# A change to a kernel

A Trainium2 kernel in Tile. Each change is traced through the code before it is run; then its result is given, and at the end why.

## The inputs

The reference program's inputs, by name, type and shape:

~~~text
x: float32 [12500, 256]
src: int32 [200000]
dst: int32 [200000]
edge_weight: float32 [200000]
L0_gnn_W: float32 [2, 4, 256, 32]
L0_gnn_b: float32 [2, 4, 32]
L0_gnn_att: float32 [1, 4, 64]
L0_gnn_scale: float32 [2, 4, 32]
L0_gnn_offset: float32 [2, 4, 32]
L1_gnn_W_msg: float32 [512, 256]
L1_gnn_b_msg: float32 [256]
L1_gnn_W_upd: float32 [512, 256]
L1_gnn_b_upd: float32 [256]
L1_gnn_gamma: float32 [256]
L1_gnn_beta: float32 [256]
~~~

## The kernel

This version passes the check below. Parts that the changes do not touch are left out, as marked.

~~~python
from collections import defaultdict, deque
from contextlib import ExitStack
import concourse.bass as bass
import concourse.tile as tile
from concourse import mybir
from concourse._compat import with_exitstack
import concourse._compat as _compat
def _warn_once_fixed(msg, *args, **kwargs):
    kwargs.pop("level", None)
_compat.warn_once_per_call_stack = _warn_once_fixed
_compat.log.warn_once_per_call_stack = _warn_once_fixed
FT = mybir.dt.float32
FR = mybir.dt.float32r
BF = mybir.dt.bfloat16
I32 = mybir.dt.int32
AF = mybir.ActivationFunctionType
OP = mybir.AluOpType
AX = mybir.AxisListType
P = 128
D = 256
HD = 128
H = 4
GT = 14
NR = 16
RW = 4
MW = HD + H + 2
CAPR = 608
CROWS = (120, 120, 120, 120, 128)
TG = 8
BIG = 4096.0
MAGIC = 1.5 * 2.0 ** 23
GC = 9
# ... lines 33 to 61 left out
def kernel_body(
# ... lines 63 to 69 left out
    b0: bass.AP,
# ... lines 71 to 80 left out
):
    nc = tc.nc
    N = x.shape[0]
    E = src.shape[0]
    NB = -(-N // P)
    NT = -(-E // P)
    GE = GT * P
    NG = -(-E // GE)
    ROWS = NB * P
    ntile = [min(GT, NT - g * GT) for g in range(NG)]
    def nrows(t):
        return min(P, E - t * P)
# ... lines 93 to 96 left out
    consts = ctx.enter_context(tc.tile_pool(name="consts", bufs=1))
    dram = ctx.enter_context(tc.tile_pool(name="dram", bufs=1, space=bass.MemoryType.DRAM))
    NBX = NB + 1
    GR = P * NR // RW
    log = dram.tile([NB * CAPR + (NG + 1) * GR, RW * MW], FT, name="log")
    reld = dram.tile([NG, P * NR], BF, name="reld")
# ... lines 103 to 105 left out
    def bcast_row(ap1d, n):
        return ap1d.rearrange("(o n) -> o n", o=1).to_broadcast([P, n])
    srcf = consts.tile([P, NT], FT, name="srcf")
    rel = consts.tile([P, NT], FT, name="rel")
    srci = srcf.bitcast(I32)
    basei = consts.tile([1, NG], I32, name="basei")
    baseB = consts.tile([P, NG], FT, name="baseB")
    baseP = consts.tile([P, NG], FT, name="baseP")
    dcol = consts.tile([P, NG], FT, name="dcol")
# ... lines 115 to 118 left out
    iotac = consts.tile([P, P], FT, name="iotac")
# ... lines 120 to 123 left out
    pos = consts.tile([NBX, 1], FT, name="pos")
    mx = consts.tile([NBX, 1], FT, name="mx")
    over = consts.tile([NBX, 1], FT, name="over")
    nc.gpsimd.iota(dpj, pattern=[[-1, P]], base=0, channel_multiplier=1,
                   allow_small_or_imprecise_dtypes=True)
    nc.gpsimd.iota(iotac, pattern=[[1, P]], base=0, channel_multiplier=0,
                   allow_small_or_imprecise_dtypes=True)
    nc.gpsimd.iota(pcol, pattern=[[0, 1]], base=0, channel_multiplier=1,
                   allow_small_or_imprecise_dtypes=True)
    nc.vector.memset(ones, 1.0)
# ... lines 134 to 140 stand in the diff
    b0b = consts.tile([P, D], FT, name="b0b")
    atb = consts.tile([P, 2, H, 32], FT, name="atb")
    scb = consts.tile([P, D], FT, name="scb")
    ofb = consts.tile([P, D], FT, name="ofb")
    mvs = consts.tile([P, NB, 2], FT, name="mvs")
    rsd = consts.tile([P, NB], FT, name="rsd")
    nmr = consts.tile([P, NB], FT, name="nmr")
    def load_l0_consts():
        w0v = w0.rearrange("o h (c p) k -> p c (o h) k", p=P)
        for c in range(2):
            nc.scalar.dma_start(w0s[:, c], w0v[:, c])
        nc.scalar.dma_start(b0b, bcast_row(b0.rearrange("o h k -> (o h k)"), D))
        for o in range(2):
            nc.scalar.dma_start(atb[:, o], att[0:1, :, o * 32:(o + 1) * 32].to_broadcast([P, H, 32]))
# ... lines 155 to 159 left out
    with ExitStack() as l0:
        dcp = l0.enter_context(tc.tile_pool(name="dcp", bufs=1))
        meta = l0.enter_context(tc.tile_pool(name="meta", bufs=2))
        xin = l0.enter_context(tc.tile_pool(name="xin", bufs=4))
        feat = l0.enter_context(tc.tile_pool(name="feat", bufs=2))
        srt = l0.enter_context(tc.tile_pool(name="srt", bufs=2))
        msgp = l0.enter_context(tc.tile_pool(name="msgp", bufs=3))
        ps = l0.enter_context(tc.tile_pool(name="ps0", bufs=2, space=bass.MemoryType.PSUM))
        iotaw = dcp.tile([P, GR], FT, name="iotaw")
# ... lines 169 to 175 stand in the diff
        onesb = dcp.tile([P, 1], BF, name="onesb")
        less = dcp.tile([P, P], FT, name="less")
        less4 = dcp.tile([P, P], FT, name="less4")
# ... lines 179 to 184 stand in the diff
        capc = dcp.tile([P, 1], FT, name="capc")
        mid = dcp.tile([NBX, 1], FT, name="mid")
        GZ = NG // 2
        nc.gpsimd.iota(iotaw, pattern=[[1, RW], [RW, P]], base=0, channel_multiplier=0,
                       allow_small_or_imprecise_dtypes=True)
        nc.gpsimd.iota(roww, pattern=[[1, RW]], base=0, channel_multiplier=RW,
                       allow_small_or_imprecise_dtypes=True)
        nc.vector.tensor_single_scalar(lessb, dpj, 0.0, op=OP.is_lt)
        nc.vector.tensor_single_scalar(less, dpj, 0.0, op=OP.is_lt)
        nc.vector.tensor_single_scalar(less4, less, float(RW), op=OP.mult)
        nc.vector.tensor_copy(identb, ident)
        nc.vector.tensor_single_scalar(identk, ident, BIG, op=OP.mult)
        nc.vector.tensor_single_scalar(step, dpj, -1.0, op=OP.is_equal)
        nc.vector.tensor_tensor(step, ident, step, op=OP.subtract)
# ... lines 199 to 209 stand in the diff
        brow = dcp.tile([1, NG], I32, name="brow")
        bf = dcp.tile([1, NG], FT, name="bf")
        topc = dcp.tile([1, NG], FT, name="topc")
        nc.gpsimd.iota(topc, pattern=[[P, NG]], base=0, channel_multiplier=0,
                       allow_small_or_imprecise_dtypes=True)
        if NG > 1:
            nc.sync.dma_start(
                brow[:, 0:NG - 1],
                dst[0:(NG - 1) * GE].rearrange("(o g e) -> o g e", o=1, e=GE)[:, :, 0])
        nc.vector.memset(bf, 0.0)
        if NG > 2:
            nc.vector.tensor_scalar(bf[:, 1:NG - 1], brow[:, 1:NG - 1], float(N - P), None, op0=OP.min)
            nc.vector.tensor_tensor(bf[:, 1:NG - 1], bf[:, 1:NG - 1], topc[:, 1:NG - 1], op=OP.min)
# ... lines 223 to 229 stand in the diff
            return t0, nt, min(nt, E // P - t0)
        def meta_load(c):
            t0, nt, full = meta_span(c)
            raw[c] = []
            for i, ap in enumerate((src, dst, ew)):
                r = meta.tile([P, P], ap.dtype, name=f"mr{i}", bufs=1)
                if full < nt:
                    nc.vector.memset(r[:nt], 0)
                if full:
                    nc.sync.dma_start(r[:full], ap[t0 * P:(t0 + full) * P].rearrange("(r q) -> r q", q=P))
                if full < nt:
                    nc.sync.dma_start(r[full:nt, :E % P],
                                      ap[(t0 + full) * P:E].rearrange("(o q) -> o q", o=1))
                raw[c].append(r)
        def meta_tasks(c):
            t0, nt, full = meta_span(c)
            st = {}
            def pad():
                blk[c] = meta.tile([P, TC], BF, name="blk")
                em[c] = meta.tile([P, 5, TC], BF, name="em")
                if nt < TC:
                    nc.vector.memset(blk[c], -1.0)
                    nc.vector.memset(em[c], 0.0)
            def column(i):
                def f():
                    v = r = raw[c][i]
                    if i < 2:
                        v = meta.tile([P, P], FT, name=f"mf{i}", bufs=1)
                        nc.vector.tensor_copy(v[:nt], r[:nt])
                    st["pt"] = ps.tile([P, 512], FT, name="tp")
                    nc.tensor.transpose(st["pt"][:, :nt], v[:nt], ident[:nt, :nt])
                    if i == 2:
                        st["adj"] = meta.tile([P, TC], FT, name="adj", bufs=1)
                    to = (srcf[:, t0:t0 + nt], rel[:, t0:t0 + nt], None if i < 2 else st["adj"][:, :nt])[i]
                    nc.scalar.copy(to, st["pt"][:, :nt])
                return f
            def block():
                s = meta.tile([P, TC], I32, name="mi", bufs=1)
                nc.vector.tensor_copy(s[:, :nt], srcf[:, t0:t0 + nt])
                nc.vector.tensor_single_scalar(s[:, :nt], s[:, :nt], 7, op=OP.logical_shift_right)
                nc.vector.tensor_copy(blk[c][:, :nt], s[:, :nt])
                st["s"] = s
            def place():
                nc.vector.scalar_tensor_tensor(em[c][:, 1, :nt], st["s"][:, :nt], -float(P), srcf[:, t0:t0 + nt],
                                               op0=OP.mult, op1=OP.add)
                if full < nt:
                    nc.vector.memset(blk[c][E % P:, full:nt], -1.0)
            def high():
                nc.scalar.copy(em[c][:, 2, :nt], st["adj"][:, :nt])
            def rest():
                nc.vector.tensor_tensor(st["adj"][:, :nt], st["adj"][:, :nt], em[c][:, 2, :nt], op=OP.subtract)
            def mid():
# ... lines 282 to 296 stand in the diff
        def load_group(g):
            if g < NG:
                b = base_reg(g) if g else 0
                xw[g] = xin.tile([P, D], FT, name="xw")
                nc.sync.dma_start(xw[g], x[bass.ds(b, P), :])
            if g < NB:
                xb[g] = xin.tile([P, D], FT, name="xb")
                n = min(P, N - g * P)
                if n < P:
                    nc.vector.memset(xb[g], 0.0)
                nc.sync.dma_start(xb[g][:n], x[g * P:g * P + n, :])
        def feat_tasks(g):
            ww, bb = g < NG, g < NB
            o0, o1 = (0 if bb else 1), (2 if ww else 1)
            lo, hi = o0 * HD, o1 * HD
# ... lines 312 to 316 left out
            def transposes():
                tp = ps.tile([P, 512], FT, name="tp")
                if ww:
                    for c in range(2):
                        nc.tensor.transpose(tp[:, c * P:(c + 1) * P], xw[g][:, c * P:(c + 1) * P], ident)
                if bb:
                    for c in range(2):
                        nc.tensor.transpose(tp[:, (2 + c) * P:(3 + c) * P], xb[g][:, c * P:(c + 1) * P], ident)
                st["tp"] = tp
            def keep():
                xT = feat.tile([P, 4, P], FT, name="xT")
                a, z = (0 if ww else 2), (4 if bb else 2)
                nc.scalar.copy(xT[:, a:z].rearrange("p c q -> p (c q)"), st["tp"][:, a * P:z * P])
# ... lines 330 to 333 left out
            def project():
                fp = bank[g][:, 0:D] if ww else ps.tile([P, 512], FT, name="fs")[:, 0:D]
                for o in range(o0, o1):
                    for c in range(2):
                        nc.tensor.matmul(
                            fp[:, o * HD:(o + 1) * HD], st["xT"][:, (2 + c) if o == 0 else c, :],
# ... lines 340 to 342 left out
            def bias():
# ... lines 344 to 351 left out
            def mean_sum():
                st["m"] = feat.tile([P, 2 * H], FT, name="m")
                nc.vector.tensor_reduce(st["m"][:, o0 * H:o1 * H], heads(st["R"]), AX.X, OP.add)
            def att_sum():
                st["a"] = feat.tile([P, 2 * H], FT, name="a")
                nc.vector.tensor_reduce(st["a"][:, o0 * H:o1 * H], heads(st["tm"]), AX.X, OP.add)
            def centre():
                st["F"] = F3[g] = feat.tile([P, D + H], FT, name="F", bufs=4)
                m = st["m"][:, o0 * H:o1 * H]
                nc.vector.scalar_tensor_tensor(
                    heads(st["F"]), m[:, :, None].to_broadcast([P, (o1 - o0) * H, 32]), -1.0 / 32, heads(st["R"]),
# ... lines 363 to 369 left out
            def square():
                st["q"] = feat.tile([P, HD], FT, name="q")
                nc.scalar.activation(st["q"], st["F"][:, 0:HD], AF.Square)
            def var():
                st["v"] = feat.tile([P, H], FT, name="v")
                nc.vector.tensor_reduce(st["v"], st["q"].rearrange("p (h k) -> p h k", h=H), AX.X, OP.add)
            def root():
                nc.scalar.activation(st["v"], st["v"], AF.Sqrt, bias=epsh, scale=1.0 / 32)
            def rstd():
                nc.vector.reciprocal(st["v"], st["v"])
            def norm():
                c = st["F"][:, 0:HD].rearrange("p (h k) -> p h k", h=H)
                nc.vector.tensor_tensor(c, c, st["v"][:, :, None].to_broadcast([P, H, 32]), op=OP.mult)
            def scale():
                c = st["F"][:, 0:HD]
                nc.vector.tensor_tensor(c, c, scb[:, 0:HD], op=OP.mult)
            def put():
                nc.vector.tensor_tensor(st["y"][:, 0:HD], st["y"][:, 0:HD], st["F"][:, 0:HD], op=OP.add)
# ... lines 388 to 391 left out
            return ((2, transposes), (4, keep), (6, project), (7, bias), (7, k(offsets)), (8, relu),
                    (9, att_mult), (9, mean_sum), (10, att_sum), (10, centre), (11, w(leaky_n)), (11, k(leaky_s)),
                    (11, k(square)), (12, k(var)), (13, k(root)),
                    (14, k(rstd)), (14, k(norm)), (15, k(scale)), (15, k(put)), (17, k(out_y)))
        scatters, zeros = [], []
        zero = dcp.tile([P, RW * MW], FT, name="zero")
        nc.vector.memset(zero, 0.0)
        def zero_rows(r, n):
            ins = nc.sync.dma_start(log[r:r + n, :], zero[:n]).ins
            tc.declare_no_dep(ins, group="log", reason="other rows")
# ... lines 402 to 404 left out
        def sort_tasks(g):
            c, j = divmod(g, GC)
            tl = slice(j * GT, (j + 1) * GT)
            st = {}
            CH = [(0, 5), (5, 5), (10, 4)]
            def small(name, w=1, dt=FT, bufs=2, p=NBX):
                st[name] = srt.tile([p, w], dt, name=name, bufs=bufs)
                return st[name]
            def widen():
                st["bx"] = srt.tile([P, GT, NBX], BF, name="bx")
                nc.scalar.copy(st["bx"], blk[c][:, tl, None].to_broadcast([P, GT, NBX]))
            def hot():
                st["A"] = srt.tile([P, GT, NBX], BF, name="A", bufs=3)
                nc.vector.tensor_tensor(st["A"], iotab, st["bx"], op=OP.is_equal)
            def halves():
                A = st["A"]
                C = srt.tile([P, 7, NBX], BF, name="C")
# ... lines 422 to 446 stand in the diff
                nc.tensor.matmul(st["sm"][:NBX, 1:2], less[:NBX, :NBX], r, start=True, stop=True)
                for i, v in enumerate(st["C"]):
                    nc.tensor.matmul(st["V"], lessb, v, start=(i == 0), stop=False)
                nc.tensor.matmul(st["V"], r.to_broadcast([NBX, P]), less4[:NBX, :NBX],
# ... lines 451 to 465 stand in the diff
                nc.vector.tensor_scalar(small("Z", GR), iotaw[:NBX], st["b0"], None, op0=OP.is_ge)
            def place_mm(i):
                def f():
                    a, n = CH[i]
                    wp = st["w", i] = ps.tile([P, 512], FT, name="wp")
                    o = wp[:, :n * NBX]
                    for k, v in enumerate(("vh", "vl")):
                        nc.tensor.matmul(o, identb, st[v][:, None, :].to_broadcast([P, n, NBX]),
                                         start=(k == 0), stop=False)
                    nc.tensor.matmul(o, identk, st["A"][:, a:a + n],
                                     start=False, stop=True)
                return f
            def steps():
                nc.tensor.matmul(st["sm"][:NBX, 2:3], step[:NBX, :NBX], st["dl"], start=True, stop=True)
            def steps_keep():
                nc.scalar.copy(small("ds"), st["sm"][:NBX, 2:3])
            def target():
                for k in range(RW):
                    nc.tensor.matmul(st["sm"][:, 4 + k:5 + k],
                                     st["Z"][:, k * P:(k + 1) * P], st["ds"],
                                     start=True, stop=True)
            def index():
                nc.vector.tensor_tensor(small("ix", RW, I32, bufs=4, p=P), st["sm"][:, 4:4 + RW], roww, op=OP.add)
            def place_max(i):
                def f():
                    a, n = CH[i]
                    if i == 0:
                        small("sl", GT, p=P)
                    w = st.pop(("w", i))
                    for k in range(n):
                        nc.scalar.activation(small("junk", NBX, BF, p=P), w[:, k * NBX:(k + 1) * NBX], AF.Relu,
                                             bias=nbig, accum_out=st["sl"][:, a + k:a + k + 1])
# ... lines 498 to 549 stand in the diff
                def f():
                    r0, n = 3 * i, min(3, NR - 3 * i)
                    nc.scalar.copy(st["m"][:, r0:r0 + n, 0:HD + H],
                                   st.pop(("mp", i))[:, :n * (HD + H)].rearrange("p (r w) -> p r w", r=n))
                return f
            def scatter(k):
                def f():
                    ins = nc.gpsimd.indirect_dma_start(
                        out=log[:, :], out_offset=bass.IndirectOffsetOnAxis(ap=st["ix"][:, k:k + 1], axis=0),
                        in_=st["m"][:, k * RW:(k + 1) * RW].rearrange("p r w -> p (r w)"), in_offset=None).ins
                    tc.declare_no_dep(ins, group="log", reason="no two rows are the same")
                    tc.declare_no_dep(ins, group="zero", reason="other rows")
                    tc.add_to_no_dep_group("log", ins)
                    scatters.append(ins)
# ... lines 564 to 578 stand in the diff
        load_l0_consts()
        load_group(1)
        load_norm_consts()
# ... lines 582 to 589 stand in the diff
        nc.vector.tensor_scalar(baseP, baseB, pcol, None, op0=OP.add)
# ... lines 591 to 596 stand in the diff
            if g > 1:
                work[t0 - 10].append(lambda g=g: load_group(g))
            if g < NG:
                for t, f in sort_tasks(g):
                    work[t0 + t].append(f)
            for t, f in feat_tasks(g):
                if f is not None:
                    work[t0 + t].append(f)
        for c in range(1, -(-NG // GC)):
            t0 = TG * GC * c
            work[t0 - 34].append(lambda c=c: meta_load(c))
            for k, f in enumerate(meta_tasks(c)):
                work[t0 - 22 + 2 * k].append(f)
# ... lines 610 to 615 left out
        lim = dcp.tile([P, 1], FT, name="lim")
        bad2 = dcp.tile([P, 1], FT, name="bad2")
        nc.vector.tensor_scalar(lim[:NBX], pcol[:NBX], NB - 0.5, 1.0e9, op0=OP.is_gt, op1=OP.mult)
        nc.vector.tensor_single_scalar(lim[:NBX], lim[:NBX], float(CAPR), op=OP.add)
        nc.vector.tensor_tensor(over, pos, lim[:NBX], op=OP.is_gt)
        nc.vector.tensor_scalar(lim[:NBX], pcol[:NBX], NB - 1.5, float(CAPR - CROWS[-1]),
                                op0=OP.is_lt, op1=OP.mult)
        nc.vector.tensor_tensor(bad2[:NBX], pos, lim[:NBX], op=OP.is_lt)
        nc.vector.tensor_tensor(over, over, bad2[:NBX], op=OP.add)
        nc.vector.tensor_scalar(lim[:NBX], pcol[:NBX], NB - 1.5, 1.0e9, op0=OP.is_gt, op1=OP.mult)
# ... lines 626 to 631 stand in the diff
    bmb = late.tile([P, D], FT, name="bmb")
    wms = late.tile([P, 4, D], FT, name="wms")
    wmc = late.tile([P, 2, D], FT, name="wmc")
    xin = ctx.enter_context(tc.tile_pool(name="xin1", bufs=8))
    wk = ctx.enter_context(tc.tile_pool(name="wk", bufs=2))
    nc.scalar.dma_start(wms, wm.rearrange("(c p) n -> p c n", p=P))
    nc.scalar.dma_start(bmb, bcast_row(bm, D))
    xw = {}
    Q = {}
# ... lines 641 to 647 left out
    def prep(g, ps, b1, b2=1):
        st = {}
        c = [slice(0, P), slice(P, D)]
        def transposes():
            tp = ps.tile([P, D], FT, name="tp", bufs=b1)
            for i in range(2):
                nc.tensor.transpose(tp[:, c[i]], xw[g][:, c[i]], ident)
            st["tp"] = tp
        def keep():
            xT = wk.tile([P, D], FT, name="xT", bufs=4)
            nc.scalar.copy(xT, st["tp"])
            Q[g] = {"xT": xT}
        def mm0():
            st["qp"] = ps.tile([P, D], FT, name="qm", bufs=b2)
# ... lines 662 to 664 left out
        def bias():
            st["qf"] = wk.tile([P, D], FT, name="qf", bufs=1)
            nc.vector.tensor_tensor(st["qf"], st["qp"], bmb, op=OP.add)
        def high():
            st["qh"] = wk.tile([P, D], FR, name="qh", bufs=3)
            nc.vector.tensor_copy(st["qh"], st["qf"])
        def low():
            ql = wk.tile([P, D], FR, name="ql", bufs=3)
            nc.vector.tensor_tensor(ql, st["qf"], st["qh"].bitcast(FT), op=OP.subtract)
            Q[g]["hl"] = (st["qh"], ql)
        def add(work, s):
# ... lines 676 to 679 left out
            work.add(s + 4, bias)
            work.add(s + 5, high, low)
        return add
    with ExitStack() as bar:
        lgp = bar.enter_context(tc.tile_pool(name="lgp", bufs=12))
        bw = bar.enter_context(tc.tile_pool(name="bw", bufs=2))
        ps = bar.enter_context(tc.tile_pool(name="ps1", bufs=2, space=bass.MemoryType.PSUM))
        iotap = ps.tile([P, P], FT, name="iotap", bufs=1)
        nc.vector.tensor_copy(iotap, iotac)
# ... lines 689 to 698 left out
        NK = len(CROWS)
        lg, oh2, sums = {}, {}, {}
        def log_load(b, k):
            r, n = b * CAPR + sum(CROWS[:k]), CROWS[k]
            lg[b, k] = lgp.tile([P, 2, RW, MW], FT, name="lg")
            ins = nc.sync.dma_start(lg[b, k][:n, 0].rearrange("p r w -> p (r w)"), log[r:r + n, :]).ins
            if b == 0:
                for p in scatters[-32:]:
                    tc.add_manual_dep(ins, p.name, sync_dep, reason="all rows are in the log")
        def log_hot(b, k):
            t, n = lg[b, k], CROWS[k]
            e = nc.vector if k == NK - 1 else nc.gpsimd
            e.tensor_tensor(t[:n, 1, :, 0:HD].rearrange("p r (h k) -> p r h k", h=H),
                            t[:n, 0, :, 0:HD].rearrange("p r (h k) -> p r h k", h=H),
                            t[:n, 0, :, HD:HD + H, None].to_broadcast([n, RW, H, 32]), op=OP.mult)
            o = oh2[b, k] = lgp.tile([P, RW, P], FT, name="o2", bufs=4)
            for r in range(RW):
                nc.vector.tensor_scalar(o[:n, r], iotap[:n], t[:n, 0, r, MW - 2:MW - 1], t[:n, 0, r, MW - 1:MW],
                                        op0=OP.is_equal, op1=OP.mult)
        def log_sum(b, k):
            t, o, n = lg.pop((b, k)), oh2.pop((b, k)), CROWS[k]
            if k == 0:
                sums[b] = ps.tile([P, D], FT, name="sum", bufs=2)
            for r in range(RW):
                nc.tensor.matmul(sums[b], o[:n, r], t[:n, :, r, 0:HD],
                                 start=(k == 0 and r == 0), stop=(k == NK - 1 and r == RW - 1))
        def log_keep(b):
# ... lines 726 to 728 left out
            nc.scalar.copy(S[q][:, i], sums.pop(b))
        bs = {}
        def heads_a(q):
            b, n = spans[q]
            A = bw.tile([P, BB, HD], FT, name="A")
            nc.vector.tensor_tensor(A[:, :n].rearrange("p b (h k) -> p b h k", h=H),
                                    S[q][:, :n, 0:HD].rearrange("p b (h k) -> p b h k", h=H),
                                    atts[:, b:b + n, :, None].to_broadcast([P, n, H, 32]), op=OP.mult)
            nc.vector.tensor_tensor(A[:, :n], A[:, :n], S[q][:, :n, HD:D], op=OP.add)
            bs[q] = {"A": A}
        def heads_s(q):
            b, n = spans[q]
            bs[q]["Q"] = S.pop(q)[:, :, 0:HD]
            nc.scalar.activation(bs[q]["Q"][:, :n], bs[q]["A"][:, :n], AF.Square)
        def heads_b(q):
            b, n = spans[q]
            v = bw.tile([P, BB * H], FT, name="v")
            nc.vector.tensor_reduce(v[:, :n * H].rearrange("p (b h) -> p b h", h=H),
                                    bs[q]["Q"][:, :n].rearrange("p b (h k) -> p b h k", h=H), AX.X, OP.add)
            bs[q]["v"] = v
        def heads_r(q):
            b, n = spans[q]
            v = bs[q]["v"]
            nc.scalar.activation(v[:, :n * H], v[:, :n * H], AF.Sqrt, bias=epsh, scale=1.0 / 32)
        def heads_c(q):
# ... lines 754 to 757 left out
            nc.vector.tensor_tensor(A3, A3, v[:, :n * H, None].to_broadcast([P, n * H, 32]), op=OP.mult)
        def heads_d(q):
# ... lines 760 to 762 left out
            e.tensor_tensor(A[:, :n], A[:, :n], scb[:, None, HD:D].to_broadcast([P, n, HD]), op=OP.mult)
            y = ys[q][:, :n, HD:D]
# ... lines 765 to 772 left out
        def root(q):
            b, n = spans[q]
            nc.scalar.activation(rsd[:, b:b + n], mvs[:, b:b + n, 1], AF.Sqrt, bias=epsn, scale=1.0)
# ... lines 776 to 783 left out
        def proj_t(b):
            q, i, n = owner[b]
            pps[b] = ps.tile([P, D], FT, name="tp")
            for c in range(2):
                nc.tensor.transpose(pps[b][:, c * P:(c + 1) * P], ys[q][:, i, c * P:(c + 1) * P], ident)
        def proj_k(b):
            xTs[b] = bw.tile([P, D], FT, name="xT", bufs=4)
            nc.scalar.copy(xTs[b], pps.pop(b))
        def proj_m(b):
            pps[b] = ps.tile([P, D], FT, name="qm", bufs=3)
# ... lines 794 to 796 left out
        def proj_s(b):
            t = bw.tile([P, D], FT, name="pt", bufs=6)
            nc.scalar.activation(t, pps.pop(b), AF.Copy, scale=rsd[:, b:b + 1])
            nc.scalar.dma_start(pd[b * P:(b + 1) * P, :], t)
        def store_x1(b):
            q, i, n = owner[b]
            t = bw.tile([P, D], FT, name="x1b", bufs=4)
            nc.scalar.activation(t, ys[q][:, i], AF.Identity, bias=nmr[:, b:b + 1], scale=rsd[:, b:b + 1])
# ... lines 805 to 810 left out
        def centre_proj():
            cs = ps.tile([P, D], FT, name="tp")
# ... lines 813 to 828 left out
        for q, (b, n) in enumerate(spans):
            t0 = (b + n) * NK + 3
            for d, f in ((0, heads_a), (1, heads_s), (2, heads_b), (3, heads_r), (4, heads_c), (5, heads_d),
                         (8, stats), (9, root), (10, rstd), (10, offset)):
                work[t0 + d].append(lambda q=q, f=f: f(q))
            work[b * NK].append(lambda q=q: load_y(q))
            for i in range(n):
                for d, f in ((8, proj_t), (9, proj_k), (11, proj_m), (13, proj_s), (13, store_x1)):
                    work[t0 + d + (NK - 1) * i].append(lambda b=b, i=i, f=f: f(b + i))
            tend = max(tend, t0 + 13 + (NK - 1) * (n - 1))
        early = Side()
        for g in range(min(2, NG)):
            early.add(tend - 30 + g, lambda g=g: load_group(g))
            prep(g, ps, 2, 3)(early, tend - 10 + 4 * g)
        if NG > 2:
# ... lines 844 to 859 left out
    with ExitStack() as l1:
        fin = l1.enter_context(tc.tile_pool(name="fin", bufs=2))
        gat = l1.enter_context(tc.tile_pool(name="gat", bufs=8))
        oh = l1.enter_context(tc.tile_pool(name="oh1", bufs=3))
        ps = l1.enter_context(tc.tile_pool(name="ps2", bufs=2, space=bass.MemoryType.PSUM))
        def finish(g):
            st = {}
            c = [slice(0, P), slice(P, D)]
            def total():
                aggs[g] = fin.tile([P, D], FT, name="ag")
                nc.scalar.copy(aggs[g], agg.pop(g))
            def shift():
                if g + 1 < NG:
                    se = fin.tile([P, P], FT, name="se")
                    nc.vector.tensor_scalar(se, dpj, dcol[:, g:g + 1], None, op0=OP.is_equal)
                    Q[g]["se"] = se
            def transposes():
                tp = ps.tile([P, D], FT, name="tp", bufs=1)
                for i in range(2):
                    nc.tensor.transpose(tp[:, c[i]], aggs[g][:, c[i]], ident)
                st["tp"] = tp
            def keep():
                st["aT"] = fin.tile([P, D], FT, name="aT")
                nc.scalar.copy(st["aT"], st["tp"])
            def upd(i):
                def f():
                    if i == 0:
                        st["up"] = ps.tile([P, D], FT, name="up", bufs=1)
                    a = Q[g]["xT"] if i < 2 else st["aT"]
                    nc.tensor.matmul(st["up"], a[:, c[i % 2]], wus[:, i, :], start=(i == 0), stop=(i == 3))
                return f
            def bias():
# ... lines 892 to 898 left out
            def aggr():
                st["mv"] = fin.tile([P, 2], FT, name="mv", bufs=4)
                st["rs"] = fin.tile([P, 1], FT, name="rs", bufs=4)
                nc.vector.bn_aggr(st["mv"], st["bst"])
            def root():
                nc.scalar.activation(st["rs"], st["mv"][:, 1:2], AF.Sqrt, bias=epsn, scale=1.0)
            def recip():
                nc.vector.reciprocal(st["rs"], st["rs"])
                st["nm"] = fin.tile([P, 1], FT, name="nm", bufs=4)
                nc.vector.scalar_tensor_tensor(st["nm"], st["mv"][:, 0:1], -1.0, st["rs"],
                                               op0=OP.mult, op1=OP.mult)
            def apply(name):
                def f():
                    nm = st["nm"]
                    y = st["h"] if name == "h" else fin.tile([P, D], FT, name=name)
                    nc.scalar.activation(y, st["h"], AF.Identity, bias=nm, scale=st["rs"])
                    st[name] = y
# ... lines 916 to 920 left out
            def add(work, s):
                rate = {NG - 2: 0.7, NG - 1: 0.5}.get(g, 1.0)
# ... lines 923 to 928 left out
                for k, f in enumerate((bias, relu, stats, aggr, root, recip, apply("h"), elem(gab, OP.mult),
# ... lines 930 to 933 left out
        def check(work, s):
            one = lambda n, w: wk.tile([P, w], FT, name=n, bufs=1)
            bad, ext = one("bad", 5), one("ext", 6)
            tail, nf = E % P, E // P
            views = [(dcol, P, 128.0)]
            if nf:
                views.append((rel[:, :nf], P, 127.0))
            if tail:
                views.append((rel[:tail, nf:NT], tail, 127.0))
# ... lines 943 to 948 left out
            def low(i):
# ... lines 950 to 957 left out
            def rows():
# ... lines 959 to 962 left out
                pf = ps.tile([P, D], FT, name="tp", bufs=1)
# ... lines 964 to 979 left out
        st = {}
# ... lines 981 to 989 left out
        def full(s):
# ... lines 991 to 1004 left out
            oTs[s] = oh.tile([P, 2 * P], FR, name="oT")
# ... lines 1006 to 1008 left out
        def stage_a(s):
            g, j, n, k = steps[s]
            t0 = g * GT + j
            o = oh.tile([P, 2, P], FT, name="o", bufs=4)
            oT = oTs.pop(s)
# ... lines 1014 to 1100 left out
def slow_path(tc, x, src, dst, ew, out, c):
    nc = tc.nc
    N, E = x.shape[0], src.shape[0]
    rn = max(r for r in range(1, P + 1) if N % r == 0)
    re = max(r for r in range(1, P + 1) if E % r == 0)
    with ExitStack() as ctx:
        dram = ctx.enter_context(tc.tile_pool(name="sdram", bufs=1, space=bass.MemoryType.DRAM))
        sb = ctx.enter_context(tc.tile_pool(name="ssb", bufs=1))
        ps = ctx.enter_context(tc.tile_pool(name="sps", bufs=1, space=bass.MemoryType.PSUM))
        table = lambda name, w, extra=0: dram.tile([N + extra, w], FT, name=name)
        gt, st, yt, at = table("s_g", D), table("s_sum", D, P), table("s_y", D), table("s_att", H)
# ... lines 1112 to 1124 left out
        def transposed(t, r, name):
            tT = sb.tile([P, 2, r], FT, name=name)
            for i in range(2):
                tp = ps.tile([P, r], FT, name="stp")
# ... lines 1129 to 1154 left out
        def norm(t, r, name):
            bst, mv, o = tile_(r, 6, name + "s"), tile_(r, 2, name + "a"), tile_(r, D, name)
# ... lines 1157 to 1161 left out
        def column(ap, i, r, name, dt):
            t = tile_(r, 1, name, dt)
            nc.sync.dma_start(t, ap.rearrange("(e o) -> e o", o=1)[bass.ds(i, r), :])
            return t
# ... lines 1166 to 1193 left out
            nc.vector.tensor_tensor(f, acc, c["b0"][:r], op=OP.add)
# ... lines 1195 to 1217 left out
            t, y, a = tile_(r, D, "st"), tile_(r, D, "sy"), tile_(r, H, "sat")
# ... lines 1219 to 1278 left out
~~~

## The check

Each version is built for the chip and then run in the instruction-level simulator with its race detector on. The run must end, and the outputs must be finite and agree with the reference within bounds. A version can fail by a data race, a semaphore race, a deadlock, NaN or inf, wrong values, a read of memory that it has not written, or a refusal by the build. The simulator fills memory that was never written with NaN and refuses most reads of bytes that still belong to an earlier tile. Tile gives a tile its slot at its first write; tiles of one tag take their slots in the order in which the code first writes them, while other ready work may be reordered; a deadlock over slots is found when the kernel is built.

## Change 1, to the kernel above

~~~diff
--- before.py
+++ after.py
@@ -134,7 +134,6 @@
     nc.vector.memset(epsh, EPS_H)
     nc.vector.memset(epsn, EPS_N)
     nc.vector.memset(pos, 0.0)
-    nc.vector.memset(mx, 0.0)
     nc.vector.tensor_single_scalar(ident, dpj, 0.0, op=OP.is_equal)
     nc.vector.tensor_single_scalar(tri, dpj, 0.0, op=OP.is_ge)
     w0s = consts.tile([P, 2, 8, 32], FT, name="w0s")
@@ -169,7 +168,7 @@
         iotab = dcp.tile([P, GT, NBX], BF, name="iotab")
         iotaq = dcp.tile([P, P, GT], BF, name="iotaq")
         iotar = dcp.tile([P, NR, GT], BF, name="iotar")
-        nlater = dcp.tile([P, GT, GT], BF, name="nlater")
+        later = dcp.tile([P, GT, GT], BF, name="later")
         identb = dcp.tile([P, P], BF, name="identb")
         identk = dcp.tile([P, P], BF, name="identk")
         lessb = dcp.tile([P, P], BF, name="lessb")
@@ -179,6 +178,7 @@
         step = dcp.tile([P, P], FT, name="step")
         pcol1 = dcp.tile([P, 1], FT, name="pcol1")
         roww = dcp.tile([P, RW], FT, name="roww")
+        begun = dcp.tile([NBX, NG], FT, name="begun")
         nbig = dcp.tile([P, 1], FT, name="nbig")
         nc.vector.memset(nbig, -BIG)
         quart = dcp.tile([P, 1], FT, name="quart")
@@ -199,11 +199,10 @@
         nc.vector.memset(onesb, 1.0)
         nc.vector.tensor_single_scalar(pcol1, pcol, 1.0, op=OP.add)
         nc.vector.tensor_copy(iotab, iotac[:, None, 0:NBX].to_broadcast([P, GT, NBX]))
-        nc.vector.tensor_copy(iotar, iotac[:, 0:NR, None].to_broadcast([P, NR, GT]))
-        nc.vector.tensor_copy(iotaq, iotac[:, :, None].to_broadcast([P, P, GT]))
-        nc.vector.tensor_tensor(nlater, iotac[:, 0:GT, None].to_broadcast([P, GT, GT]),
-                                iotac[:, None, 0:GT].to_broadcast([P, GT, GT]), op=OP.is_le)
-        nc.vector.tensor_single_scalar(nlater, nlater, 256.0, op=OP.mult)
+        nc.vector.tensor_single_scalar(iotar, iotac[:, 0:NR, None].to_broadcast([P, NR, GT]), 0.5 - NR / 2, op=OP.add)
+        nc.vector.tensor_single_scalar(iotaq, iotac[:, :, None].to_broadcast([P, P, GT]), float(NR), op=OP.mult)
+        nc.vector.tensor_tensor(later, iotac[:, 0:GT, None].to_broadcast([P, GT, GT]),
+                                iotac[:, None, 0:GT].to_broadcast([P, GT, GT]), op=OP.is_gt)
         nc.vector.tensor_scalar(quart, pcol, NB - 0.5, float(GR), op0=OP.is_gt, op1=OP.mult)
         nc.vector.tensor_single_scalar(quart, quart, 0.5 - 0.5 / RW, op=OP.add)
         nc.vector.tensor_single_scalar(capc, pcol, float(CAPR), op=OP.mult)
@@ -223,7 +222,7 @@
         nc.vector.memset(bf[:, NG - 1:NG], float(N - P))
         nc.vector.tensor_copy(basei, bf)
         TC = GC * GT
-        raw, blk, em = {}, {}, {}
+        raw, blk, em, twin = {}, {}, {}, {}
         def meta_span(c):
             t0 = c * TC
             nt = min(TC, NT - t0)
@@ -282,15 +281,36 @@
                 nc.scalar.copy(em[c][:, 3, :nt], st["adj"][:, :nt])
             def low():
                 nc.vector.tensor_tensor(em[c][:, 4, :nt], st["adj"][:, :nt], em[c][:, 3, :nt], op=OP.subtract)
-            return [pad, column(0), column(1), block, column(2), place, high, rest, mid, low]
-        def rel_group(g):
-            c, j = divmod(g, GC)
-            n = ntile[g]
-            sl = slice(g * GT, g * GT + n)
-            nc.vector.tensor_scalar(rel[:, sl], rel[:, sl], baseB[:, g:g + 1], None, op0=OP.subtract)
-            nc.vector.tensor_single_scalar(em[c][:, 0, j * GT:j * GT + n], rel[:, sl], 1.0, op=OP.add)
-            if g * GE + n * P > E:
-                nc.vector.memset(em[c][E % P:, 0, j * GT + n - 1:j * GT + n], 0.0)
+            def windows():
+                n9 = -(-nt // GT)
+                v = rel[:, t0:t0 + nt]
+                if nt == n9 * GT:
+                    v = v.rearrange("p (g t) -> p g t", t=GT)
+                    b = baseB[:, c * GC:c * GC + n9, None].to_broadcast([P, n9, GT])
+                    nc.vector.tensor_tensor(v, v, b, op=OP.subtract)
+                else:
+                    for i in range(n9):
+                        z = v[:, i * GT:min((i + 1) * GT, nt)]
+                        nc.vector.tensor_scalar(z, z, baseB[:, c * GC + i:c * GC + i + 1], None, op0=OP.subtract)
+                nc.vector.tensor_single_scalar(em[c][:, 0, :nt], rel[:, t0:t0 + nt], 1.0, op=OP.add)
+                if full < nt:
+                    nc.vector.memset(em[c][E % P:, 0, full:nt], 0.0)
+            def twins(k):
+                def f():
+                    b = blk[c].rearrange("p (g t) -> p g t", t=GT)
+                    if k == 0:
+                        e = st["e"] = meta.tile([P, GC, GT, GT], BF, name="e", bufs=1)
+                        nc.vector.tensor_tensor(e, b[:, :, :, None].to_broadcast([P, GC, GT, GT]),
+                                                b[:, :, None, :].to_broadcast([P, GC, GT, GT]), op=OP.is_equal)
+                    elif k == 1:
+                        e = st["e"]
+                        nc.vector.tensor_tensor(e, e, later[:, None].to_broadcast([P, GC, GT, GT]), op=OP.mult)
+                    else:
+                        twin[c] = meta.tile([P, GC, GT], FT, name="twin")
+                        nc.vector.tensor_reduce(twin[c], st["e"], AX.X, OP.add)
+                return f
+            return [pad, column(0), column(1), block, column(2), place, high, rest, mid, low, windows,
+                    twins(0), twins(1), twins(2)]
         xw = {}
         xb = {}
         F3 = {}
@@ -422,25 +442,16 @@
                 nc.vector.tensor_tensor(C, A[:, 0:7], A[:, 7:14], op=OP.add)
                 nc.vector.tensor_tensor(C[:, 0:3], C[:, 0:3], C[:, 3:6], op=OP.add)
                 st["C"] = [C[:, i] for i in (0, 1, 2, 6)]
-            def twins():
-                e = srt.tile([P, GT, GT], BF, name="e")
-                b = blk[c][:, tl]
-                nc.gpsimd.tensor_tensor(e, b[:, :, None].to_broadcast([P, GT, GT]),
-                                        b[:, None, :].to_broadcast([P, GT, GT]), op=OP.subtract)
-                nc.gpsimd.tensor_tensor(e, e, nlater, op=OP.add)
-                st["e"] = e
-            def twin_sum():
-                nc.vector.tensor_single_scalar(st["e"], st["e"], 0.0, op=OP.is_equal)
-                nc.vector.tensor_reduce(small("d", GT, p=P), st["e"], AX.X, OP.add)
             def ranks():
                 bank[g] = ps.tile([P, 512], FT, name="fs")
                 st["sm"] = bank[g][:, D + P:]
                 st["V"] = bank[g][:, D:D + NBX]
                 for i, v in enumerate(st["C"]):
                     nc.tensor.matmul(st["sm"][:NBX, 0:1], v, onesb, start=(i == 0), stop=(i == 3))
+            def quarter():
+                nc.scalar.activation(small("rows"), st["sm"][:NBX, 0:1], AF.Identity, bias=quart[:NBX], scale=1.0 / RW)
             def rows():
-                r = small("rows")
-                nc.vector.tensor_scalar(r, st["sm"][:NBX, 0:1], 1.0 / RW, quart[:NBX], op0=OP.mult, op1=OP.add)
+                r = st["rows"]
                 nc.vector.tensor_scalar(r, r, MAGIC, -MAGIC, op0=OP.add, op1=OP.add)
             def begins():
                 r = st["rows"]
@@ -451,15 +462,13 @@
                                  start=False, stop=True)
             def vhigh():
                 nc.scalar.copy(small("vh", NBX, BF, p=P), st["V"])
-                nc.scalar.copy(small("b0"), st["sm"][:NBX, 1:2])
+                st["b0"] = begun[:, g:g + 1]
+                nc.scalar.copy(st["b0"], st["sm"][:NBX, 1:2])
             def vlow():
                 nc.vector.tensor_tensor(small("vl", NBX, BF, p=P), st["V"], st["vh"], op=OP.subtract)
             def shift():
-                dl = small("dl")
-                nc.vector.tensor_tensor(dl, pos, st["b0"], op=OP.subtract)
-                nc.vector.tensor_tensor(dl, dl, capc[:NBX], op=OP.add)
+                nc.vector.scalar_tensor_tensor(small("dl"), pos, capc[:NBX], st["b0"], op0=OP.add, op1=OP.subtract)
                 nc.vector.tensor_tensor(pos, pos, st["rows"], op=OP.add)
-                nc.vector.tensor_tensor(mx, mx, st["b0"], op=OP.max)
                 if g == GZ - 1:
                     nc.vector.tensor_copy(mid, pos)
             def reach():
@@ -498,52 +507,54 @@
                 return f
             def split():
                 sl = st["sl"]
-                q, r, f = small("q", GT, BF, p=P), small("r", GT, BF, p=P), small("f", GT, p=P)
-                nc.vector.tensor_tensor(sl, sl, st["d"], op=OP.add)
-                nc.vector.tensor_scalar(f, sl, 1.0 / NR, 0.5 / NR - 0.5, op0=OP.mult, op1=OP.add)
-                nc.vector.tensor_scalar(q, f, MAGIC, -MAGIC, op0=OP.add, op1=OP.add)
-                nc.vector.scalar_tensor_tensor(r, q, -float(NR), sl, op0=OP.mult, op1=OP.add)
+                q, r = small("q", GT, BF, p=P), small("r", GT, BF, p=P)
+                nc.vector.scalar_tensor_tensor(sl, sl, 0.5 - NR / 2, twin[c][:, j], op0=OP.add, op1=OP.add)
+                nc.vector.tensor_scalar(q, sl, MAGIC * NR, -MAGIC * NR, op0=OP.add, op1=OP.add)
+                nc.vector.tensor_tensor(r, sl, q, op=OP.subtract)
             def hot_r():
                 st["rh"] = srt.tile([P, NR, GT], BF, name="rh")
                 nc.vector.tensor_tensor(st["rh"], iotar, st["r"][:, None, :].to_broadcast([P, NR, GT]),
                                         op=OP.is_equal)
             def goods():
-                st["mv"] = srt.tile([P, GT, NR, 5], BF, name="mv")
-                nc.gpsimd.tensor_tensor(
-                    st["mv"], st["rh"].rearrange("p r t -> p t r")[:, :, :, None].to_broadcast([P, GT, NR, 5]),
-                    em[c][:, :, tl].rearrange("p m t -> p t m")[:, :, None, :].to_broadcast([P, GT, NR, 5]),
-                    op=OP.mult)
+                st["mv"] = srt.tile([P, NR, 5, GT], BF, name="mv")
+                nc.vector.tensor_tensor(st["mv"], st["rh"][:, :, None, :].to_broadcast([P, NR, 5, GT]),
+                                        em[c][:, None, :, tl].to_broadcast([P, NR, 5, GT]), op=OP.mult)
             def hot_q():
                 st["qh"] = srt.tile([P, P, GT], BF, name="qh")
                 nc.vector.tensor_tensor(st["qh"], iotaq, st["q"][:, None, :].to_broadcast([P, P, GT]),
                                         op=OP.is_equal)
             def permute():
-                mv = st["mv"].rearrange("p t r m -> p t (r m)")
+                mv = st["mv"].rearrange("p r m t -> p (r m) t")
                 for t in range(GT):
-                    nc.tensor.matmul(st["sm"][:, 16:16 + 5 * NR], st["qh"][:, :, t], mv[:, t],
+                    nc.tensor.matmul(st["sm"][:, 16:16 + 5 * NR], st["qh"][:, :, t], mv[:, :, t],
                                      start=(t == 0), stop=(t == GT - 1))
                 st["go"] = st["sm"][:, 16:16 + 5 * NR].rearrange("p (r m) -> p r m", m=5)
             def rel_keep():
                 nc.scalar.copy(small("rs", NR, BF, p=P), st["go"][:, :, 0])
+            def rel_turn():
+                st["tp"] = ps.tile([P, 512], FT, name="tp")
+                nc.tensor.matmul(st["tp"][:NR, :P], st["rs"], identb, start=True, stop=True)
+            def rel_row():
+                nc.scalar.copy(small("rT", P, BF, p=NR), st["tp"][:NR, :P])
             def extras():
                 m = st["m"] = msgp.tile([P, NR, MW], FT, name="m")
                 nc.vector.tensor_copy(m[:, :, MW - 2], st["go"][:, :, 1])
                 nc.vector.tensor_reduce(m[:, :, MW - 1], st["go"][:, :, 2:5], AX.X, OP.add)
             def rel_out():
-                nc.sync.dma_start(reld[g].rearrange("(p r) -> p r", r=NR), st["rs"])
+                nc.sync.dma_start(reld[g].rearrange("(r p) -> r p", p=P), st["rT"])
             def rel_in():
                 st["rr"] = srt.tile([P, P * NR], BF, name="rr")
                 nc.sync.dma_start(st["rr"], bcast_row(reld[g], P * NR))
             def hot_n():
                 oT = srt.tile([P, P * NR], FT, name="oT")
                 nc.vector.tensor_scalar(oT, st["rr"], pcol1, None, op0=OP.is_equal)
-                st["oT"] = oT.rearrange("p (q r) -> p q r", r=NR)
+                st["oT"] = oT.rearrange("p (r q) -> p r q", q=P)
             def message(i):
                 def f():
                     r0, n = 3 * i, min(3, NR - 3 * i)
                     mp = st["mp", i] = ps.tile([P, 512], FT, name="mp")
                     for r in range(n):
-                        nc.tensor.matmul(mp[:, r * (HD + H):(r + 1) * (HD + H)], st["oT"][:, :, r0 + r],
+                        nc.tensor.matmul(mp[:, r * (HD + H):(r + 1) * (HD + H)], st["oT"][:, r0 + r],
                                          F3[g][:, HD:], start=True, stop=True)
                 return f
             def evict(i):
@@ -564,15 +575,15 @@
                     for p in zeros[-16:] if g >= GZ else zeros[:nz0] if g < 2 else []:
                         tc.add_manual_dep(ins, p.name, sync_dep, reason="the rows left over are zero")
                 return f
-            tasks = [(-3, widen), (-1, hot), (-1, halves), (0, lambda: rel_group(g)), (0, twins),
-                     (1, ranks), (2, rows), (2, twin_sum),
+            tasks = [(-4, widen), (-2, hot), (-2, halves), (0, ranks), (1, quarter), (2, rows),
                      (3, begins), (4, vhigh), (5, vlow), (5, shift), (5, reach), (6, place_mm(0)), (6, place_mm(1)),
                      (6, steps), (7, place_max(0)), (8, place_max(1)), (8, steps_keep), (9, place_mm(2)),
                      (10, target), (10, place_max(2)), (11, index), (11, split), (12, hot_r), (12, goods), (12, hot_q),
-                     (15, permute), (16, rel_keep), (16, extras), (17, rel_out), (19, rel_in), (22, hot_n)]
-            tasks += [(24 + i, message(i)) for i in range(6)]
-            tasks += [(25 + i, evict(i)) for i in range(6)]
-            tasks += [(27, scatter(0)), (28, scatter(1)), (29, scatter(2)), (31, scatter(3))]
+                     (14, permute), (15, rel_keep), (15, extras), (16, rel_turn), (17, rel_row), (18, rel_out),
+                     (20, rel_in), (23, hot_n)]
+            tasks += [(25 + i, message(i)) for i in range(6)]
+            tasks += [(26 + i, evict(i)) for i in range(6)]
+            tasks += [(28, scatter(0)), (29, scatter(1)), (30, scatter(2)), (32, scatter(3))]
             return tasks
         meta_load(0)
         load_group(0)
@@ -582,8 +593,6 @@
         for r in range((NB - 1) * CAPR, NB * CAPR, P):
             zero_rows(r, min(P, NB * CAPR - r))
         nz0 = len(zeros)
-        for f in meta_tasks(0):
-            f()
         bp = ps.tile([P, 512], FT, name="fs")
         nc.tensor.matmul(bp[:, :NG], ones[0:1, :], bf, start=True, stop=True)
         nc.vector.tensor_copy(baseB, bp[:, :NG])
@@ -591,6 +600,8 @@
         nc.vector.memset(dcol, 0.0)
         if NG > 1:
             nc.vector.tensor_tensor(dcol[:, 0:NG - 1], baseB[:, 1:NG], baseB[:, 0:NG - 1], op=OP.subtract)
+        for f in meta_tasks(0):
+            f()
         work = defaultdict(list)
         for g in range(max(NG, NB)):
             t0 = TG * g
@@ -626,6 +637,7 @@
         nc.vector.tensor_single_scalar(lim[:NBX], lim[:NBX], float(CAPR - CROWS[-1]), op=OP.add)
         nc.vector.tensor_tensor(bad2[:NBX], mid, lim[:NBX], op=OP.is_gt)
         nc.vector.tensor_tensor(over, over, bad2[:NBX], op=OP.add)
+        nc.vector.tensor_reduce(mx, begun, AX.X, OP.max)
         nc.vector.tensor_single_scalar(bad2[:NBX], mx, float(GR), op=OP.is_gt)
         nc.vector.tensor_tensor(over, over, bad2[:NBX], op=OP.add)
     late = ctx.enter_context(tc.tile_pool(name="late", bufs=1))
~~~

### Trace

1. Inventory, in diff order.
- `mx` loses its memset.
- `nlater` becomes `later` (BF [P,14,14]); new `begun` [NBX,NG].
- `iotar` becomes i-7.5 and `iotaq` becomes 16i.
- A dict `twin` is added. `rel_group` goes; `windows` and `twins(0..2)` join `meta_tasks`, with tags `e` (one slot) and `twin` (two).
- Group tasks `twins` and `twin_sum` go. `quarter` on ScalarE feeds `rows`; `b0` becomes a column of `begun`; `shift` is fused.
- `split` has new rounding; `goods` moves to VectorE with `mv` as [P,NR,5,GT].
- `rel_turn` and `rel_row` are new, on PSUM tag `tp` and SBUF tag `rT`. `reld` changes layout and `oT` its view.
- The timetable shifts; `meta_tasks(0)` moves behind `baseB`; a final reduce writes `mx`.

2. `mx`: does anything read it unwritten? The old running maximum in `shift` is removed. `nc.vector.tensor_reduce(mx, begun, AX.X, OP.max)` writes all [NBX,1] just before `tensor_single_scalar(bad2[:NBX], mx, ...)`. `begun` needs every column: `vhigh` runs for g=0..NG-1, each `nc.scalar.copy(st["b0"], ...)` filling NBX rows of column g. The begins are nonnegative, so the old zero floor adds nothing. Closed.

3. Twin counts. The old value was b-b'+256·(t<=t')==0, hence equality with t>t'. The new is `is_equal` times `later`, with `iotac[t] > iotac[t']`: the same pairs. For a short chunk, `pad` fills `blk` with -1 when nt<TC, and `place` fills the tail partitions of the last column; both precede `twins(0)` in the list. All GC·GT = 126 columns are written. The operands have three free dims, and the reduce yields fp32 [P,9,14]. `twin[c][:, j]` is [P,14], matching `sl`.

4. Chunk timing. For c=1, t0=72: pad at 50, block at 56, place at 60, low at 68, `windows` (k=10) at 70, twins at 72, 74, 76. Group 9 has `widen` at 68, `split` at 83 and `goods` at 84, so every producer is emitted first. For c=0 all fourteen run before the work dict. With two slots, `em[2]` takes the slot of `em[0]`: pad of c=2 is at 122, while the last `goods` of chunk 0 (g=8) is at 76. `e` is reused only after `twins(2)` of the preceding chunk. No slot cycle appears.

5. `windows` reads `baseB`. Before chunk 0 it is written by `nc.vector.tensor_copy(baseB, bp[:, :NG])`, now ahead of `meta_tasks(0)`. With a full 126 columns, n9=9 and `baseB[:, c*9:c*9+9]` broadcasts over 14; otherwise the loop treats each group with its own column, the last slice ending at nt. The tail memset of `em[...,0,full:nt]` hits the one partial column, as the old one did. Each group of `rel` is subtracted once.

6. `quarter`: count/4 + quart with quart 0.375 on the first NB rows (GR more on the last), a [NBX,1] pointer bias on ScalarE reading PSUM. The Trainium skill's ScalarE page gives func(scale·in+bias), with one rounding; count 1 gives 0.625, count 4 gives 1.375, count 5 gives 1.625, and MAGIC rounds them to 1, 1, 2. `rows` works in place at step 2, before `begins` at 3. `shift` computes (pos+capc)-b0, the old sum in another order on small integers.

7. `split` arithmetic. sl becomes s-7.5. MAGIC·16 = 1.5·2^27, where the fp32 spacing is 16. For s=0 the value -7.5 rounds to 0; s=15 gives 7.5, to 0; s=16 gives 8.5, to 16; s=2047 gives 2039.5, to 2032. No ties occur. r lies in -7.5..7.5, exact in bf16; q=16a with a<=127 needs seven bits, exact. `iotar` and `iotaq` hold the same values. Unmatched padding may land in slots 0..13, but its `em` entries are zero and add nothing.

8. `goods` and `permute`: `mv` [P,16,5,14] viewed as `p (r m) t`, and `mv[:, :, t]` gives 80 columns ordered r then m, which `st["go"]` unpacks the same way. The output is columns 16..95 of `sm`, i.e. 400..479 of the bank.

9. Does `rel_turn` break a PSUM bank? It uses `tp`, not `fs`. Matmul of `rs` [128,16] with `identb` gives [16,128], bf16 on both sides, start and stop set. Rotation: g's `rel_turn` at 8g+16 and `rel_row` at 8g+17; feature `transposes` of g+2 at 8g+18 and `keep` at 8g+20; meta columns finish within one call. Each reader is emitted before its slot's next writer. The four tags at two slots still make eight banks.

10. `fs`: `ranks` of g+2 is now at 8g+16, and needs `bank[g]` free. Its last readers `rel_keep` and `extras` are at 8g+15. Does a `first_mm` elsewhere clear an open group? The PSUM page of the Trainium skill says the clear covers the bank's bits, not data. In bank g, `project` is at 6, `steps` at 6, `target` at 10, `permute` at 14; each group's matmuls are emitted together. The accumulating groups stay apart in that listing.

11. `reld`: `rT` row r, column p goes to r·128+p through `"(r p) -> r p"`. `rel_in` broadcasts it, `hot_n` compares with `pcol1`, and `oT` viewed as `(r q)` gives `oT[:, r0+r]` = [P,128], message row q for that r. The write at 18 and read at 20 share tile `reld`, which Tile tracks. Values 0..128 are exact in bf16.

12. Lifetimes. `m` runs from 15 to 32 and its third successor starts at 39. `ix` runs from 11 to 32, with four slots and reuse at 43. `F` is read at 25..30, reuse at 42. `A` is written at -2, read to 9, reuse at 22. `oT` is read to 30, reuse at 39. All close. Space grows by about 4 KiB (`e` 3528 against 784, `twin` 1008, `rT` 512); the total cannot be formed. The loop that drains `work` is left out, so the new earliest key -4 is not checked there.

13. No printed line yields a fault. The riskiest new access is the read of `twin[c]` and `em[c][:,0]` from chunk-wide producers; the times 70..76 against 83 and 84, with `baseB` written before chunk 0, close it. The remaining doubt is unseen space and the drain loop. The forecast is a pass.

Verdict before the run: it passes the check (chance of passing: 84 in 100).

### Result

The version passed the check.

## Why change 1 passed

A near version read memory that it had not written, or went out of bounds:

~~~text
RuntimeError: Attempt to read data for sbuf tensor baseB_70 (id: 9) accessed memory that's uninitialized
~~~

From that version to this one:

~~~diff
--- before.py
+++ after.py
@@ -594,6 +594,4 @@
             zero_rows(r, min(P, NB * CAPR - r))
         nz0 = len(zeros)
-        for f in meta_tasks(0):
-            f()
         bp = ps.tile([P, 512], FT, name="fs")
         nc.tensor.matmul(bp[:, :NG], ones[0:1, :], bf, start=True, stop=True)
@@ -603,4 +601,6 @@
         if NG > 1:
             nc.vector.tensor_tensor(dcol[:, 0:NG - 1], baseB[:, 1:NG], baseB[:, 0:NG - 1], op=OP.subtract)
+        for f in meta_tasks(0):
+            f()
         work = defaultdict(list)
         for g in range(max(NG, NB)):
~~~

The easiest place to break was the new early reader of `baseB`. In the kernel before the change, `rel_group` read `baseB[:, g:g + 1]` as a group task, added to `work` after `baseB` was written, so `meta_tasks(0)` could safely come first. The change moves that subtraction into `windows`, which `meta_tasks` returns. Running chunk 0 therefore now reads `baseB[:, c * GC:c * GC + n9, None]` or its per-column form.

The line that keeps this right is `nc.vector.tensor_copy(baseB, bp[:, :NG])`, with the loop `for f in meta_tasks(0):` now below it. All NG columns are written before any window is subtracted. Later chunks run from `work`, which is filled afterwards.

The near version differs only in having that loop above the copy, and its message says `baseB` was read while "uninitialized". The message names the tensor but not the reader; `windows` is likely, as the only function of `meta_tasks` printed here that reads `baseB`. The rule comes from the message: such a read, of SBUF bytes not yet written, is refused. A copy that comes later in the code gives an earlier read no value to wait for.

The other new accesses also have writers first: `begun` is filled column by column by `vhigh` before the final reduce, and `twin[c]` is written by step 76 for group 9's `split` at 83.

On a chip. No chip run of this version is shown, and a pass in the simulator leaves that open.

The trace in hindsight. The forecast was right. Step 5 decided it: it found that `windows` reads `baseB` and that the copy now precedes `meta_tasks(0)`; step 13 named the same line. The near run confirms that this order matters.

One detail of step 5 is false. It says "With a full 126 columns, n9=9 ...; otherwise the loop", but the test is `nt == n9 * GT`, so any multiple of 14 takes the broadcast branch: nt=112 gives n9=8. Both branches subtract the same base, so the finding stands.

Step 12 left the space total and the drain of key -4 open, resting on left-out lines. The pass settles both for the tested build and run.

To carry over. When per-group work that reads a table is moved into a per-chunk task list, check whether the first chunk's list is run before the line that writes the table.
